# A change to a kernel

A Trainium2 kernel in raw Bass. Each change is traced through the code before it is run; then its result is given, and at the end why.

## The inputs

From the reference program:

~~~python
kernel_name = 'mk_adj_resnorm_d4_adj_r2_af9d91'
~~~

The reference program's inputs, by name, type and shape:

~~~text
x: float32 [64, 128, 128]
adj: float32 [64, 128, 128]
L0_gnn_W_rel: float32 [128, 128]
L0_gnn_b_rel: float32 [128]
L0_gnn_W_root: float32 [128, 128]
L0_gnn_ln_gamma: float32 [128]
L0_gnn_ln_beta: float32 [128]
L1_gnn_w_se: float32 [3, 128]
L1_gnn_b_se: float32 [3]
L1_gnn_conv1_w: float32 [128, 128, 1]
L1_gnn_bn1_g: float32 [128]
L1_gnn_bn1_b: float32 [128]
L1_gnn_bn1_m: float32 [128]
L1_gnn_bn1_v: float32 [128]
L1_gnn_conv2_w: float32 [128, 128, 17]
L1_gnn_bn2_g: float32 [128]
L1_gnn_bn2_b: float32 [128]
L1_gnn_bn2_m: float32 [128]
L1_gnn_bn2_v: float32 [128]
L1_gnn_w_msg: float32 [128, 128]
L1_gnn_b_msg: float32 [128]
L1_gnn_w_ih: float32 [384, 256]
L1_gnn_b_ih: float32 [384]
L1_gnn_w_hh: float32 [384, 128]
L1_gnn_b_hh: float32 [384]
L2_gnn_W0: float32 [256, 128]
L2_gnn_b0: float32 [256]
L2_gnn_W1: float32 [128, 256]
L2_gnn_b1: float32 [128]
L3_gnn_eps: float32 [1]
L3_gnn_W1: float32 [128, 256]
L3_gnn_b1: float32 [256]
L3_gnn_W2: float32 [256, 128]
L3_gnn_b2: float32 [128]
~~~

## The kernel

This version passes the check below. Parts that the changes do not touch are left out, as marked.

~~~python
from contextlib import ExitStack
import numpy as np
import concourse.bass as bass
from concourse import mybir
F32 = mybir.dt.float32
U32 = mybir.dt.uint32
ALU = mybir.AluOpType
ACT = mybir.ActivationFunctionType
X = mybir.AxisListType.X
B, N, D = 64, 128, 128
LEAF = 16
NL = N // LEAF
LQ = NL // 2
LEVELS = (32, 64, 128)
PANELS = ((0, 2), (2, 4)) + tuple((b0, 8) for b0 in range(6, N - 2, 8))
TILES = 4
SWEEPS = 40
ROOT_ITERS = 8
GB = 16
EPS = 2.0 ** -24
ROWS = ("w_keep", "w_new", "e_keep", "e_new", "pole", "weight", "z")
PLANES = (["ident", "iota", "above", "own", f"cut{LEVELS[0]}"] + [f"block{s}" for s in LEVELS]
# ... lines 23 to 29 stand in the diff
        out[f"cut{s}"] = c == (r // s) * s + s // 2 - 1 + (r % s >= s // 2)
    for s in range(7):
        h = 1 << s
        out[f"upper{s}"] = (r // (2 * h) == c // (2 * h)) & (r % (2 * h) < h) & (c % (2 * h) >= h)
    return np.stack([out[n] for n in PLANES], 1).astype(np.float32)
def leaf_consts():
    i = np.arange(LEAF)
    eye = np.eye(LEAF, dtype=np.float32)
    row = np.concatenate([i, i - 100, eye.ravel(), eye[::-1].ravel()]).astype(np.float32)
    return np.broadcast_to(row, (128, row.size)).copy()
# ... lines 40 to 47 left out
    def go(self, ins):
        self.n += 1
        ins.then_inc(self.sem, 1)
        return self.n
# ... lines 52 to 55 left out
        self.n = 0
def graph_net(nc, args, outs):
    ctx = ExitStack()
    with ctx:
        def sb(name, shape, dt=F32):
            return ctx.enter_context(nc.sbuf_tensor(name, shape, dt))
        def sem(name):
# ... lines 63 to 69 stand in the diff
        leaf_v_dram = scratch("leaf_v_dram", (B, NL, LEAF, LEAF))
        rows_dram = scratch("rows_dram", (B * len(ROWS) * N,))
        x2_dram = scratch("x2_dram", (B, N, D))
        vt_dram = scratch("vt_dram", (B, N, N))
        plane = sb("plane", [N, len(PLANES), N])
        big_a = sb("big_a", [128, N * N])
        big_b = sb("big_b", [128, N * N])
        small = sb("small", [128, 64])
        psum = ctx.enter_context(nc.psum_tensor("psum", [128, 8, 512], F32))
        pl = {n: plane[:, i, :] for i, n in enumerate(PLANES)}
        ident = pl["ident"]
# ... lines 81 to 85 left out
        adj_g = big_b[0:B, :].rearrange("g (i j) -> g i j", i=N)
        lap_g = big_a[0:B, :].rearrange("g (i j) -> g i j", i=N)
        iota_g = pl["iota"][0:B, :]
        HALF = N // 2
        PAIRS = 2 * 8
        AW = N + PAIRS
        SLOTS = B if TILES == 1 else 128
        SPAN, OWNED, MW = 128 // TILES, B // TILES, SLOTS // TILES
        a_at = 0
        def carve(*shape):
            nonlocal a_at
            size = int(np.prod(shape))
            flat = big_a[:, a_at:a_at + size]
            a_at += size
            names = " ".join("abcd"[:len(shape)])
            return flat.rearrange(f"p ({names}) -> p {names}", **dict(zip("abcd", shape)))
        anode = carve(B, AW)
# ... lines 103 to 113 stand in the diff
        gs_h = sb("gs", [128, 40])
        tri_g = sb("tri_g", [B, 3, N]) if TILES > 1 else tri_h[0:B]
        tri, tau_all, gvec, gs = tri_g[:, 0:2], tri_g[:, 2], gvec_h[0:B], gs_h[0:B]
        deg = sb("deg", [B, N])
        disq = sb("disq", [B, N])
        tau_k = sb("tau_k", [N, B])
        leafc = sb("leafc", [128, 2 * LEAF + 2 * LEAF * LEAF])
        lane_at = 0
        def lane(*shape):
            nonlocal lane_at
            size = int(np.prod(shape))
            flat = big_b[:, lane_at:lane_at + size]
            lane_at += size
# ... lines 127 to 129 left out
        l_tri = lane(2, LQ, LEAF)
        l_z = lane(LQ, LEAF, LEAF)
        l_t = lane(10, LQ, LEAF)
        l_seq = lane(4, LQ, LEAF)
        l_cs = lane(2, LQ, LEAF)
        l_s = lane(64, LQ)
        l_rot = lane(4, LQ, 2, LEAF)
# ... lines 137 to 143 stand in the diff
        g_ds = sb("g_ds", [B, N])
        g_zs = sb("g_zs", [B, N])
        g_on = sb("g_on", [B, N])
        g_rank = sb("g_rank", [B, N])
        g_rows = sb("g_rows", [B, len(ROWS), N])
        g_dall = sb("g_dall", [B, N])
        g_onout = sb("g_onout", [B, N])
# ... lines 151 to 159 left out
        tri_stored = sem("tri_stored")
# ... lines 161 to 166 left out
        def S(name):
            if name not in all_sem:
                all_sem[name] = sem(name)
            return all_sem[name]
# ... lines 171 to 173 left out
        def v_laplacian(v, st):
# ... lines 175 to 180 left out
            diag = big_b[0:B, ::N + 1]
            st(v.tensor_tensor(diag, diag, deg[:, :], ALU.subtract))
            st(v.tensor_tensor(adj_g, adj_g, over(disq[:, :], N, 2), ALU.mult))
            st(v.tensor_tensor(adj_g, adj_g, over(disq[:, :], N, 1), ALU.mult))
            st(v.tensor_tensor(lap_g, adj_g, adj_g.rearrange("g i j -> g j i"), ALU.add))
            st(v.tensor_scalar(adj_g, lap_g, -0.5, None, ALU.mult))
            v.sem_inc(S("lap_ready"), 1)
        def v_tridiagonal(v, st, lp):
# ... lines 189 to 197 stand in the diff
            vec = lambda i: gvec_h[0:SLOTS, i, :]
            col, stale, base, red, scaled, coef, junk = (vec(i) for i in range(7))
            own = pl["own"][0:SLOTS, 0:4]
# ... lines 201 to 207 stand in the diff
                n_x = lp.go(v.tensor_tensor_reduce(junk[:, x], col[:, x], col[:, x], 1.0, 0.0, ALU.mult, ALU.add, s2x))
                lp.go(v.tensor_copy(d_[:, k:k + 1], col[:, k:k + 1]))
                if j > 0:
                    lp.go(v.tensor_copy(P[:, k + 1:, 2 * j - 1], w_rows[0:SLOTS, (k - 1) % 4, k + 1:]))
                lp.after(n_x)
                v.scalar_tensor_tensor(s2, al, al, s2x, ALU.mult, ALU.add).then_inc(root_wanted, 1)
                lp.go(v.tensor_scalar(nz, s2x, 0.0, None, ALU.is_gt))
# ... lines 215 to 222 left out
                lp(v.scalar_tensor_tensor(t0, s2, t0, rt, ALU.mult, ALU.add))
                lp(v.scalar_tensor_tensor(t0, t0, t1, al, ALU.mult, ALU.subtract))
                n_b = lp.go(v.scalar_tensor_tensor(b1, t0, nnz, nz1, ALU.mult, ALU.add))
                n_e = lp.go(v.scalar_tensor_tensor(be, t0, nz, al, ALU.mult, ALU.add))
                lp.go(v.tensor_tensor(db, t0, nz, ALU.mult))
                lp.after(n_b)
                n_b = lp.go(v.reciprocal(b1, b1))
# ... lines 230 to 236 stand in the diff
                lp.after(n_e)
                lp(v.tensor_tensor(tau, bs, db, ALU.mult))
                n_h = lp.go(v.scalar_tensor_tensor(half_tau2, tau, 0.5, tau, ALU.mult, ALU.mult))
                lp.go(v.tensor_scalar(neg_tau, tau, -1.0, None, ALU.mult))
                lp.go(v.tensor_copy(tau_[:, k:k + 1], tau))
# ... lines 242 to 248 stand in the diff
                    if j:
                        lp.go(v.tensor_copy(coef[:, 0:many:2], P[:, k + 1, 1:many:2]))
                        lp(v.tensor_copy(coef[:, 1:many:2], P[:, k + 1, 0:many:2]))
                        lp(v.tensor_tensor(T[:, live, 0:many], P[:, live, 0:many], over(coef[:, 0:many], w, 1), ALU.mult))
                        lp(v.tensor_reduce(base[:, live], T[:, live, 0:many], X, ALU.add))
                    v.wait_ge(S("columns_ps"), TILES * (k_panel + 1))
                    if j:
# ... lines 256 to 261 stand in the diff
                y = psum[0:SLOTS, 0, 0:4 * (w + many)].rearrange("p (r n) -> p r n", r=4)
                if j:
                    dots = y[:, :, w:].rearrange("p r d -> p d r")
                    n_d = lp.go(v.tensor_tensor(part[:, 0:many, :], dots, over(own, many, 1), ALU.mult))
                n_y = lp.go(v.tensor_tensor(T[:, live, 0:4], y[:, :, 0:w].rearrange("p r n -> p n r"), over(own, w, 1), ALU.mult))
                if j:
                    lp.after(n_d)
                    lp(v.tensor_reduce(coef[:, 0:many], part[:, 0:many, :], X, ALU.add))
                    lp.go(v.tensor_tensor(T[:, live, 4:4 + many], P[:, live, 0:many], over(coef[:, 0:many], w, 1), ALU.mult))
                lp.after(lp.n)
                lp(v.tensor_reduce(red[:, live], T[:, live, 0:4 + many], X, ALU.add))
                n_p = lp.go(v.tensor_tensor_reduce(junk[:, live], red[:, live], vk, 1.0, 0.0, ALU.mult, ALU.add, pv))
                lp.go(v.tensor_scalar(scaled[:, live], red[:, live], neg_tau, None, ALU.mult))
# ... lines 275 to 281 stand in the diff
                if u < size - 1:
                    lp(v.tensor_tensor(base[:, live], base[:, live], wn, ALU.add))
                    lp(v.scalar_tensor_tensor(col[:, live], vk, wn[:, 0:1], base[:, live], ALU.mult, ALU.add))
            part = scan_part[0:SLOTS]
            for k_panel, (b0, size) in enumerate(PANELS):
                v.wait_ge(S("first_ps"), TILES * (k_panel + 1))
                lp(v.tensor_copy(col[:, b0:], psum[0:SLOTS, 1, b0:N]))
                for u in range(size):
                    reflect(b0 + u, u)
# ... lines 291 to 301 stand in the diff
            st(v.tensor_copy(e_[:, N - 2:N - 1], psum[0:SLOTS, 1, N - 1:N]))
            v.wait_ge(S("columns_ps"), TILES * (len(PANELS) + 1))
# ... lines 304 to 310 stand in the diff
            st(v.tensor_scalar(g1(20), g1(20), 1e-30, None, ALU.max))
            st(v.reciprocal(g1(21), g1(20)))
            st(v.tensor_scalar(tri[:, :, :], tri[:, :, :], g1(21), None, ALU.mult))
            st(v.scalar_tensor_tensor(gvec[:, 0, :], tri[:, 1, :], -1.0, tri[:, 1, :], ALU.mult, ALU.max))
            cut = gvec[:, 0, LEAF - 1:N - 1:LEAF]
            for dd in (tri[:, 0, LEAF - 1:N - 1:LEAF], tri[:, 0, LEAF:N:LEAF]):
                st(v.tensor_tensor(dd, dd, cut, ALU.subtract))
            st(v.tensor_copy(gvec[:, 5, :], tri[:, 1, :]))
            v.sem_inc(tri_ready, 1)
        def v_leaves(v, st, lp):
# ... lines 321 to 329 left out
            rows = lambda ap: over(ap, LQ, 1)
# ... lines 331 to 376 left out
            with v.Fori(0, SWEEPS) as sw:
# ... lines 378 to 382 left out
                lp(v.tensor_tensor(t16(2), rows(i16), per(lo), ALU.is_ge))
                lp(v.tensor_tensor(t16(3), t16(1), t16(2), ALU.is_lt))
                lp(v.tensor_tensor(t16(3), t16(3), rows(i16m), ALU.mult))
                lp(v.tensor_reduce(t0, t16(3), X, ALU.min))
                lp(v.tensor_scalar(lo, t0, 100.0, float(LEAF - 1), ALU.add, ALU.min))
                lp(v.tensor_tensor(t16(2), rows(i16), per(lo), ALU.is_ge))
                lp(v.tensor_tensor(t16(1), t16(1), t16(2), ALU.mult))
                lp(v.tensor_tensor(t16(1), t16(1), rows(i16m), ALU.mult))
                lp(v.tensor_reduce(t0, t16(1), X, ALU.min))
                lp(v.tensor_scalar(m, t0, 100.0, None, ALU.add))
                lp(v.tensor_tensor(t16(0), rows(i16), per(m), ALU.not_equal))
# ... lines 394 to 398 left out
                lp(v.tensor_tensor(oh, rows(i16), per(lo), ALU.is_equal))
# ... lines 400 to 432 left out
                lp.go(v.tensor_tensor(bbm, rows(i16), per(m), ALU.is_lt))
# ... lines 434 to 466 left out
                up, dn = slice(1, LEAF), slice(0, L1)
# ... lines 468 to 489 left out
                lp(v.tensor_tensor(kin, rows(i16), per(lo), ALU.is_ge))
                lp.go(v.tensor_tensor(t0, t2, t1, ALU.subtract))
                lp.go(v.scalar_tensor_tensor(ct, el, -2.0, ct, ALU.mult, ALU.mult))
                lp(v.tensor_tensor(t16(8), rows(i16), per(m), ALU.is_lt))
# ... lines 494 to 574 left out
        def p_rotate(p, lp):
            p.sem_inc(S("rotated"), 1)
            with p.Fori(0, SWEEPS) as sw:
                p.wait_ge(S("rotations_ready"), sw + 1)
                for i in reversed(range(LEAF - 1)):
                    pair = l_z[:, :, i:i + 2, :].rearrange("p q c r -> p q (c r)")
                    by_c, by_s = l_rot[:, 2 * (i % 2)], l_rot[:, 2 * (i % 2) + 1]
# ... lines 582 to 584 left out
                    lp(p.tensor_tensor(fl(by_s), pair, each(1), ALU.mult))
                    lp.go(p.tensor_tensor(l_z[:, :, i + 1, :], by_c[:, :, 1], by_s[:, :, 0], ALU.add))
                    lp(p.tensor_tensor(l_z[:, :, i, :], by_c[:, :, 0], by_s[:, :, 1], ALU.subtract))
# ... lines 588 to 596 left out
        row_tiles = big_a[:, 0:len(ROWS) * WIDE].rearrange("p (r w) -> p r w", r=len(ROWS))
        m_t, m_r, perm_w, deflate_w, sec_w, m_w = (slot(big_b, i) for i in range(6))
        perm, deflate, sec, w_full = full(perm_w), full(deflate_w), full(sec_w), full(m_w)
        mask_t = full(m_t)
        sc_w = big_a[0:B, 0:17 * N].rearrange("g (i n) -> g i n", n=N)
        scan_h = big_a[:, 17 * N:17 * N + 6 * 64].rearrange("p (i n) -> p i n", n=64)
        ms = sb("ms", [N, 30, B])
        col_names = ("rank", "pole", "weight", "on", "d", "zn", "dn")
        col = {n: cols[:, i, :] for i, n in enumerate(col_names)}
        def v_level_rows(v, st, lp, lev):
# ... lines 607 to 632 left out
            live, key = gvec[:, 1, :], gvec[:, 2, :]
            st(v.tensor_tensor(t, zb, over(rho, blk, 2), ALU.mult))
            st(v.scalar_tensor_tensor(gvec[:, 0, :], gvec[:, 0, :], -1.0, gvec[:, 0, :], ALU.mult, ALU.max))
            st(v.tensor_tensor(blocks(live), t, over(tol, blk, 2), ALU.is_gt))
            st(v.tensor_scalar(gvec[:, 0, :], live, -100.0, 100.0, ALU.mult, ALU.add))
            st(v.tensor_tensor(key, g_d[:, :], live, ALU.mult))
# ... lines 639 to 642 left out
            def side(count):
                nonlocal at_b
                at_b += count
                return big_b[:, at_b - count:at_b]
            d_j, z_j, rank_j, key_j, live_j = (side(width) for _ in range(5))
            d_i, rank_i, sorted_i, slot_i = (side(HALF) for _ in range(4))
            halves = [(slice(h * B, (h + 1) * B), slice(h * HALF, (h + 1) * HALF)) for h in range(2)]
            for part, cols_i in halves:
                cols_j = cols_i if nbl * blk == HALF else slice(0, N)
# ... lines 652 to 654 left out
                st.go(v.tensor_copy(live_j[part], live[:, cols_j]))
                st.go(v.tensor_copy(d_i[part], key[:, cols_i]))
                if blk > HALF:
                    st(v.tensor_copy(slot_i[part], pl["iota"][part, cols_i]))
                else:
                    st(v.tensor_copy(slot_i[part].rearrange("g (b i) -> g b i", i=il), over(pl["iota"][part, 0:il], nbl, 1)))
            pair = big_a[:, 0:HALF * blk].rearrange("g (b i j) -> g b i j", b=nbl, i=il)
            pair2 = big_b[:, 0:HALF * blk].rearrange("g (b i j) -> g b i j", b=nbl, i=il)
            inner = lambda ap: over(ap.rearrange("g (b j) -> g b j", b=nbl), il, 2)
            outer = lambda ap: over(ap.rearrange("g (b i) -> g b i", b=nbl), blk, 3)
            jota = over(over(pl["iota"][:, 0:blk], nbl, 1), il, 2)
# ... lines 666 to 700 left out
            st.go(v.tensor_scalar(apart, pl["iota"][0:B, :], 1000.0, 1000.0, ALU.mult, ALU.add))
# ... lines 702 to 707 left out
            tall = slice(0, nb * B) if wide else slice(0, B)
# ... lines 709 to 712 left out
            if wide:
                for b in range(nb):
                    half = slice(b * B, (b + 1) * B)
                    st.go(v.tensor_copy(r_far[half, 0, :], pd[:, b, :]))
                    st.go(v.tensor_copy(r_zk2[half, 0, :], zk2[:, b, :]))
                    st(v.tensor_copy(gs_h[half, 38:39], tol2[:, b:b + 1]))
            st(v.tensor_copy(r_q[:, :, 0], r_zk2[:, :, 0]))
            c = lambda i: sc_t[tall, i, 0:run_b[0]]
            dd_, t_, r_, rt, h_, x_, m_ = (c(i) for i in range(7))
            for k in range(1, blk):
                at = lambda ap: ap[:, :, k]
                bf = lambda ap: ap[:, :, k - 1]
                q0, zk = bf(r_q), at(r_zk2)
                n_t = lp.go(v.tensor_tensor(t_, q0, zk, ALU.add))
                n_d = lp.go(v.tensor_tensor(dd_, at(r_far), bf(r_far), ALU.subtract))
                if nb < 4:
                    lp.after(n_t)
                    n_h = lp.go(v.scalar_tensor_tensor(h_, t_, r_tol2, t_, ALU.mult, ALU.mult))
                    n_i = lp.go(v.reciprocal(rt, t_))
# ... lines 732 to 736 left out
                    lp(v.scalar_tensor_tensor(at(r_close), r_, dd_, h_, ALU.mult, ALU.is_lt))
                    lp.go(v.scalar_tensor_tensor(at(r_q), q0, at(r_close), zk, ALU.mult, ALU.add))
                    lp(v.scalar_tensor_tensor(at(r_far), x_, at(r_close), at(r_far), ALU.mult, ALU.subtract, reverse1=True))
                else:
                    n_r = lp.go(v.tensor_tensor(r_, q0, zk, ALU.mult))
                    lp.after(n_t)
                    n_h = lp.go(v.tensor_tensor(h_, t_, t_, ALU.mult))
                    n_i = lp.go(v.reciprocal(rt, t_))
# ... lines 745 to 753 left out
                    lp(v.tensor_tensor(at(r_close), r_, h_, ALU.is_lt))
                    lp(v.tensor_tensor(m_, at(r_close), q0, ALU.mult))
                    lp.go(v.tensor_tensor(at(r_q), m_, zk, ALU.add))
                    lp(v.tensor_tensor(x_, x_, m_, ALU.mult))
                    lp(v.tensor_tensor(at(r_far), at(r_far), x_, ALU.subtract))
                if k % 8 == 0 or k == blk - 1:
                    lp.rewind()
            if wide:
                for b in range(nb):
                    half = slice(b * B, (b + 1) * B)
                    for dst, src in ((pd, r_far), (pq, r_q)):
                        st.go(v.tensor_copy(dst[:, b, :], src[half, 0, :]))
                    st(v.tensor_copy(close[:, b, :], r_close[half, 0, :]))
# ... lines 767 to 812 left out
            p_row, w_row = g_rows[:, ROWS.index("pole"), :], g_rows[:, ROWS.index("weight"), :]
            st(v.tensor_tensor(w_row, g_rows[:, ROWS.index("z"), :], g_rows[:, ROWS.index("z"), :], ALU.mult))
            st(v.tensor_tensor(blocks(w_row), blocks(w_row), over(rho, blk, 2), ALU.mult))
# ... lines 816 to 822 left out
        def v_level_merge(v, st, lp, lev):
# ... lines 824 to 836 left out
            (gap, last, wsum, wn, right, org, wc, sgm, eta, fe, dfe, y0, dy, cc, aa, qq, num, den, t0, t1, on,
# ... lines 838 to 840 left out
            with v.Fori(0, nsolve) as i:
                cb = lambda n: col[n][:, bass.ds(i * gs_, gs_)]
# ... lines 843 to 881 left out
                lp(v.tensor_scalar(right, fe, -1.0, None, ALU.is_lt))
                lp(v.tensor_tensor(right, right, t0, ALU.mult))
                lp(v.tensor_tensor(right, right, on, ALU.mult))
                lp(v.tensor_tensor(org, right, gap, ALU.mult))
# ... lines 886 to 888 left out
                lp(v.tensor_tensor(t0, t0, right, ALU.mult))
                lp(v.tensor_tensor(wc, own_w, t0, ALU.add))
                lp(v.tensor_scalar(sgm, right, -2.0, 1.0, ALU.mult, ALU.add))
# ... lines 892 to 973 left out
            if not last_level:
                nxt = LEVELS[lev + 1]
                for h0 in range(0, N, nxt // 2):
                    rr = slice(h0, h0 + nxt // 2)
                    at_row = (h0 // nxt) * nxt + nxt // 2 - 1 + (h0 % nxt > 0)
                    st(v.tensor_copy(col["zn"][rr, :], vt[rr, :, at_row]))
            v.sem_inc(S("merged"), 1)
        def p_level(p, lp, lev):
# ... lines 982 to 984 left out
            with p.Fori(0, nsolve) as i:
                p.wait_ge(S("deflate_ready"), i + (SOLVES[lev] + 1))
                for u in range(subs):
                    p.wait_ge(S("perm_free"), i * subs + (NBATCH * lev + u + 1))
                    rank = col["rank"][:, bass.ds(i * gs_ + u * GB, GB)]
                    lp(p.tensor_copy(rank_c[:, :], rank))
                    lp(p.tensor_tensor(perm, over(pl["iota"], GB, 1), over(rank_c[:, :], N, 2), ALU.subtract))
# ... lines 992 to 1003 left out
        def tile4(big, at):
            return big[:, at * W4:(at + 1) * W4].rearrange("p (g n) -> p g n", g=FB)
        (xin, adjb, xm, sq4, hn, hT, adjT, hw, x1, x1T, xcT, e4, at4, msg, xnT, nn4, x2o) = (tile4(big_a, i) for i in range(17))
        hp = big_a[:, 17 * W4:17 * W4 + FB * (N + 16)].rearrange("p (g n) -> p g n", g=FB)
        rz = big_b[:, 0:2 * W4].rearrange("p (g n) -> p g n", g=FB)
        auT, au2T = big_b[0:5, 2 * W4:3 * W4], big_b[0:5, 3 * W4:4 * W4]
        (vhT, vts, vh, ut, nmat, ns, ycur, yT, mm4, ct, c2t, u4, vf, aggT, hT0, hT1, o4, x3, hT3, out4) = (
            tile4(big_b, 4 + i) for i in range(20))
# ... lines 1012 to 1014 left out
        vt_flat = vt[:, :, :].rearrange("p g n -> p (g n)")
# ... lines 1016 to 1023 left out
        at = 0
        def wcut(width):
            nonlocal at
            at += width
            return wsb[:, at - width:at]
# ... lines 1029 to 1110 left out
        def a_front(a):
# ... lines 1112 to 1114 left out
            with a.Fori(0, NF) as i:
# ... lines 1116 to 1120 left out
                a.copy(flat(hT), psum[:, 0, :]).then_inc(S("hT_ready"), 1)
                a.wait_ge(S("hw_ps"), i + 1)
                a.copy(flat(hw), psum[:, 2, :]).then_inc(S("hw_ready"), 1)
                root(4)
                a.wait_ge(S("x1T_ps"), i + 1)
                a.copy(flat(x1T), psum[:, 4, :]).then_inc(S("x1T_ready"), 1)
# ... lines 1127 to 1129 left out
                a.copy(auT, psum[0:5, 0, :]).then_inc(S("auT_ready"), 1)
# ... lines 1131 to 1135 left out
                a.copy(flat(xnT), psum[:, 0, :]).then_inc(S("xn_ready"), 1)
# ... lines 1137 to 1141 left out
        def transposes(t, bank, src, ready, parts=N):
            for g in range(FB):
                ins = t.transpose(psum[0:parts, bank, g * N:(g + 1) * N], src(g), ident)
            ins.then_inc(ready, 1)
        def pg(bank, g):
            return psum[:, bank, g * N:(g + 1) * N]
        def t_front(t):
            t.wait_ge(S("front_ready"), 1)
            with t.Fori(0, NF) as i:
# ... lines 1151 to 1176 left out
                for bank, src in ((0, au), (1, au2)):
                    for g in range(FB):
                        ins = t.transpose(psum[0:5, bank, g * N:(g + 1) * N], src[:, g, 0:5], ident)
# ... lines 1180 to 1200 left out
                for g in range(FB):
                    bank = psum[:, 4 + g, :]
                    wi = w_ih.rearrange("p (h n) -> p h n", h=2)
                    for a, b, terms in ((0, 256, 3), (256, 384, 2), (384, 512, 1)):
                        if terms >= 2:
                            t.matmul(bank[:, a:b], xcT[:, g, :], wi[:, 0, a:b], start=True, stop=False)
                            t.matmul(bank[:, a:b], xnT[:, g, :], wi[:, 1, a:b], start=False, stop=False)
                        if terms != 2:
                            wa = w_hh[:, a:b] if terms == 3 else w_hh[:, 256:384]
                            t.matmul(bank[:, a:b], x1T[:, g, :], wa, start=terms == 1, stop=False)
                        ins = t.matmul(bank[:, a:b], ones[:, :], b_g[:, a:b], start=False, stop=True)
                ins.then_inc(S("gates_ps"), 1)
        def v_tail(v, st, lp):
            v.sem_inc(S("out_ready"), 1)
            v.sem_inc(S("out_stored"), 16)
            with v.Fori(0, NF) as i:
                tk = over(tau_k[:, bass.ds(i * FB, FB)], N, 2)
                v.wait_ge(S("tail_in"), i * 48 + 48)
                v.tensor_tensor(vhT, vhT, over(pl["above"], FB, 1), ALU.mult).then_inc(S("vhT_ready"), 1)
# ... lines 1220 to 1222 left out
                lp(v.tensor_scalar(sq4[:, 0, :], ident, eps1, None, ALU.mult))
                lp(v.tensor_tensor(adjT, adjT, over(sq4[:, 0, :], FB, 1), ALU.add))
                lp(v.tensor_copy(ycur, over(ident, FB, 1)))
                lp(v.tensor_copy(yT, over(ident, FB, 1)))
# ... lines 1227 to 1248 left out
        def a_tail(a):
            with a.Fori(0, NF) as i:
# ... lines 1251 to 1254 left out
                a.copy(vts, vt[:, bass.ds(i * FB, FB), :]).then_inc(S("vts_ready"), 1)
                a.wait_ge(S("vh_ps"), i + 1)
                a.copy(flat(ut), psum[:, 1, :]).then_inc(S("ut_ready"), 1)
                for s in range(7):
                    a.wait_ge(S("ly_ps"), i * 7 + (s + 1))
                    a.copy(flat(mm4), psum[:, 4, :]).then_inc(S("ly_ready"), 1)
                    if s < 6:
                        a.wait_ge(S("yT_ps"), i * 6 + (s + 1))
                        a.copy(flat(yT), psum[:, 6, :]).then_inc(S("yT_ready"), 1)
                a.wait_ge(S("c2_ps"), i + 1)
                a.copy(flat(c2t), psum[:, 1, :]).then_inc(S("c2_ready"), 1)
                a.wait_ge(S("vf_ps"), i + 1)
                a.copy(flat(vf), psum[:, 3, :]).then_inc(S("vf_ready"), 1)
                a.wait_ge(S("aggT_ps"), i + 1)
                a.copy(flat(aggT), psum[:, 4, :]).then_inc(S("aggT_ready"), 1)
# ... lines 1270 to 1274 left out
                a.copy(flat(hT3), psum[:, 1, :]).then_inc(S("h3_ready"), 1)
# ... lines 1276 to 1279 left out
        def t_tail(t):
            with t.Fori(0, NF) as i:
# ... lines 1282 to 1285 left out
                for bank, src in ((0, vhT), (1, vts), (2, adjb)):
                    for g in range(FB):
                        ins = t.transpose(pg(bank, g), src[:, g, :], ident)
# ... lines 1289 to 1342 left out
                t.wait_ge(S("h3_ready"), i + 1)
                t.matmul(psum[:, 2, :], w3a[:, 0:D], flat(hT3), start=True, stop=True)
                t.matmul(psum[:, 3, :], w3a[:, D:2 * D], flat(hT3), start=True, stop=True).then_inc(S("hid3_ps"), 1)
                t.wait_ge(S("hid3_ready"), i * 2 + 2)
                for g in range(FB):
                    t.matmul(pg(4, g), hT0[:, g, :], w3b[:, 0:D], start=True, stop=False)
                    t.matmul(pg(4, g), hT1[:, g, :], w3b[:, D:2 * D], start=False, stop=False)
# ... lines 1350 to 1372 stand in the diff
                if k_panel:
                    t.wait_ge(S("w_column"), b0)
                    t.wait_ge(S("update_read"), 16 * k_panel)
                else:
                    t.wait_ge(S("tri_started"), 1)
# ... lines 1378 to 1399 stand in the diff
                        t.wait_ge(S("v_column"), k)
                    wide = N - k - 1 + 2 * u
                    for q in range(PER):
                        for i in range(TILES):
                            g = 4 * (i * PER + q)
                            ins = t.matmul(psum[i * SPAN:i * SPAN + MW, 0, 0:4 * wide], v_masked[:, i, q * MW:(q + 1) * MW],
                                           anode[:, g:g + 4, k + 1:N + 2 * u], start=q == 0, stop=q == PER - 1)
                            if q == PER - 1:
                                ins.then_inc(S("matvec_ps"), 1)
                    t.wait_ge(S("w_row"), k + 1)
# ... lines 1410 to 1423 stand in the diff
            v_front(v, st, lp)
            v.wait_ge(S("x2_stored"), 16 * NF + 16)
            v.sem_inc(S("front_done"), 1)
            v_laplacian(v, st)
            v_tridiagonal(v, st, lp)
            v_leaves(v, st, lp)
            v.wait_ge(leaves_in, 16 * (NL + 1))
            v.wait_ge(S("tri_ps"), 1)
            st(v.tensor_copy(tau_k[:, :], psum[:, 3, 0:B]))
            for b in range(NBATCH):
                bs = slice(b * GB, (b + 1) * GB)
                st(v.tensor_tensor(mask_t, vt[:, bs, :], over(pl[f"cut{LEVELS[0]}"], GB, 1), ALU.mult))
                st(v.tensor_reduce(col["zn"][:, bs], mask_t, X, ALU.add))
# ... lines 1437 to 1444 left out
        def _(a):
# ... lines 1446 to 1460 left out
            vt_at = lambda g0: vt[:, bass.ds(g0, GB), :]
            for lev, blk in enumerate(LEVELS):
# ... lines 1463 to 1465 left out
                with a.Fori(0, NSOLVE[lev]) as i:
                    for u in range(subs):
                        a.wait_ge(S("w_ps"), i * subs + (NBATCH * lev + u + 1))
                        a.copy(m_w, pall(0)).then_inc(S("w_copied"), 1)
# ... lines 1470 to 1476 left out
                    for u in range(subs):
                        a.wait_ge(S("sec_ps"), i * subs + (NBATCH * lev + u + 1))
                        a.copy(m_w, pall(0)).then_inc(S("secT_copied"), 1)
# ... lines 1480 to 1485 left out
        def _(t):
# ... lines 1487 to 1490 left out
            t.transpose(psum[:, 3, 0:B], tau_all[:, :], ident[0:B, 0:B]).then_inc(S("tri_ps"), 1)
            t.sem_inc(S("perm_free"), 1)
            t.sem_inc(S("sec_free"), 1)
            for lev, blk in enumerate(LEVELS):
                t.wait_ge(S("merged"), lev + 1)
                t.transpose(psum[0:B, 0, 0:N], col["dn"], ident)
                t.transpose(psum[0:B, 1, 0:N], col["zn"], ident).then_inc(S("to_graph"), 1)
                t.wait_ge(S("rows_ready"), lev + 1)
                for n, (name, src) in enumerate(NODE_COLS):
                    ins = t.transpose(psum[:, 2, n * B:(n + 1) * B], src(), ident[0:B, 0:B])
                ins.then_inc(S("to_node"), 1)
                t.wait_ge(S("to_node_read"), lev + 1)
                bank = lambda b, g: psum[:, b + g // 4, (g % 4) * N:(g % 4 + 1) * N]
                subs = GS[lev] // GB
                with t.Fori(0, NSOLVE[lev]) as i:
                    one = lambda g: vt[:, bass.ds(g, 1), :].rearrange("p o n -> p (o n)")
                    for u in range(subs):
                        done = NBATCH * lev + u + 1
                        t.wait_ge(S("perm_ready"), i * subs + done)
                        for g in range(GB):
                            ins = t.matmul(bank(0, g), perm[:, g, :], one(i * GS[lev] + u * GB + g), start=True, stop=True)
                        ins.then_inc(S("w_ps"), 1)
                        t.wait_ge(S("w_copied"), i * subs + done)
                        for g in range(GB):
                            ins = t.matmul(bank(4, g), deflate[:, g, :], w_full[:, g, :], start=True, stop=True)
# ... lines 1516 to 1520 left out
                    for u in range(subs):
                        done = NBATCH * lev + u + 1
                        t.wait_ge(S("sec_ready"), i * subs + done)
                        for g in range(GB):
                            ins = t.transpose(bank(0, g), sec[:, g, :], ident)
# ... lines 1526 to 1528 left out
                            t.sem_inc(S("sec_free"), 1)
                        for g in range(GB):
                            ins = t.matmul(bank(4, g), w_full[:, g, :], one(i * GS[lev] + u * GB + g), start=True, stop=True)
                        ins.then_inc(S("vn_ps"), 1)
                        t.wait_ge(S("vt_new"), i * subs + done)
                    t.sem_inc(S("perm_free"), 1)
                    t.sem_inc(S("sec_free"), 1)
            t_tail(t)
# ... lines 1537 to 1550 stand in the diff
            p_rotate(p, pool_lp)
            p.sem_inc(S("deflate_spread"), 1)
            for lev in range(len(LEVELS)):
                p_level(p, pool_lp, lev)
        @block.sync
        def _(sy):
            sy.dma_start(plane[:, :, :], A["planes"]).then_inc(consts_in, 16)
            sy.dma_start(leafc[:, :], A["leaf_consts"]).then_inc(consts_in, 16)
# ... lines 1559 to 1587 left out
                sy.dma_start(x2d[:, bass.ds(i * FB, FB), :], x2o).then_inc(S("x2_stored"), 16)
            sy.wait_ge(S("x2_ready"), NF + 1)
            sy.dma_start(x2d[:, B - FB:, :], x2o).then_inc(S("x2_stored"), 16)
            sy.wait_ge(S("x2_stored"), NF * 16 + 16)
            sy.wait_ge(S("front_done"), 1)
            sy.dma_start(big_b[0:B, :], A["adj"].rearrange("g i j -> g (i j)")).then_inc(adj_g_in, 16)
            sy.wait_ge(S("lap_ready"), 1)
            sy.dma_start(lap_dram, adj_g).then_inc(S("lap_stored"), 16)
# ... lines 1596 to 1632 stand in the diff
            sy.wait_ge(leaves_ready, 1)
            sy.dma_start(leaf_d_dram.rearrange("g (h w) -> (g h) w", h=2), l_arr[:, 0].rearrange("p q i -> p (q i)"))\
                .then_inc(leaves_stored, 16)
            sy.dma_start(leaf_v_dram.rearrange("g (h q) c r -> (g h) (q c r)", h=2),
                         l_z.rearrange("p q c r -> p (q c r)")).then_inc(leaves_stored, 16)
            sy.wait_ge(leaves_stored, 32)
            sy.wait_ge(vt_cleared, 1)
            for b in range(NL):
                rr = slice(b * LEAF, (b + 1) * LEAF)
                sy.dma_start(vt[rr, :, rr], leaf_v_dram[:, b].rearrange("g c r -> c g r")).then_inc(leaves_in, 16)
            sy.dma_start(col["dn"], leaf_d_dram.rearrange("g n -> n g"), allow_slow_non_contiguous=True).then_inc(leaves_in, 16)
            for lev in range(len(LEVELS)):
                sy.wait_ge(S("rows_ready"), lev + 1)
                nb, blk = N // LEVELS[lev], LEVELS[lev]
                stored = rows_dram.rearrange("(b r g n) -> g r b n", b=nb, r=len(ROWS), g=B)
                for b in range(nb):
                    sy.dma_start(stored[:, :, b, :], g_rows[:, :, b * blk:(b + 1) * blk]).then_inc(S("rows_stored"), 16)
                sy.wait_ge(S("rows_stored"), 16 * sum(N // x for x in LEVELS[:lev + 1]))
                sy.wait_ge(S("merged"), lev + 1)
                with sy.Fori(0, NSOLVE[lev]) as i:
                    for kinds, free, came in ((slice(0, 4), "deflate_spread", "scan_rows_in"),
                                              (slice(4, len(ROWS)), "solved", "pole_rows_in")):
                        sy.wait_ge(S(free), i + (SOLVES[lev] + 1))
                        of_block = rows_dram.rearrange("(b r g n) -> b r g n", b=nb, r=len(ROWS), g=B)
                        for b in range(nb):
                            rr = slice(b * blk, (b + 1) * blk)
                            src = of_block[b][kinds, bass.ds(i * GS[lev], GS[lev]), :]
# ... lines 1660 to 1666 stand in the diff
            sy.dma_start(xin, x2d[:, 0:FB, :]).then_inc(S("tail_in"), 16)
            with sy.Fori(0, NF - 1) as i:
                sy.wait_ge(S("vh_ps"), i + 1)
                sy.dma_start(adjb, ad[:, bass.ds(i * FB + FB, FB), :]).then_inc(S("tail_in"), 16)
                sy.wait_ge(S("vc_ps"), i + 1)
                sy.dma_start(vhT, vd[:, bass.ds(i * FB + FB, FB), :]).then_inc(S("tail_in"), 16)
                sy.wait_ge(S("x3_ready"), i + 1)
# ... lines 1674 to 1708 left out
~~~

## The check

Each version is built for the chip and then run in the instruction-level simulator with its race detector on. The run must end, and the outputs must be finite and agree with the reference within bounds. A version can fail by a data race, a semaphore race, a deadlock, NaN or inf, wrong values, a read of memory that it has not written, or a refusal by the build. The simulator fills memory that was never written with NaN and refuses most reads of bytes that still belong to an earlier tile.

## Change 1, to the kernel above

~~~diff
--- before.py
+++ after.py
@@ -23,7 +23,7 @@
           + [f"{n}{s}" for s in LEVELS for n in ("diag", "super")] + [f"upper{s}" for s in range(7)])
 def planes():
     r, c = np.arange(N)[:, None], np.arange(N)[None, :]
-    out = {"ident": r == c, "iota": c + 0 * r, "above": c > r, "own": r % 4 == c}
+    out = {"ident": r == c, "iota": c + 0 * r, "above": c > r, "own": r // 2 % 4 == c}
     for s in LEVELS:
         out[f"block{s}"] = r // s == c // s
         out[f"diag{s}"], out[f"super{s}"] = c == r % s, c == r % s - 1
@@ -63,7 +63,7 @@
             return ctx.enter_context(nc.semaphore(name))
         def scratch(name, shape):
             return nc.dram_tensor(name, shape, F32, kind="Internal").ap()
-        pairs_dram = scratch("pairs_dram", (B, N, 3, N))
+        pairs_dram = scratch("pairs_dram", (N, 2, B, N))
         lap_dram = scratch("lap_dram", (B, N, N))
         tri_dram = scratch("tri_dram", (2, B, N))
         leaf_d_dram = scratch("leaf_d_dram", (B, N))
@@ -103,11 +103,12 @@
         past = carve(N, PAIRS)
         terms = carve(N, 4 + PAIRS)
         PER = 16 // TILES
-        v_masked = carve(TILES, PER * (MW + 4))
-        left = carve(8, N)
+        carve(AW)
+        v_masked = carve(TILES, PER * (MW + 8))
         w_rows = sb("w_rows", [128, 4, N])
         scan_part = sb("dot_parts", [128, PAIRS, 4])
-        v_rows = big_b.rearrange("p (k n) -> p k n", n=N)
+        VR = 8
+        v_rows = big_b[:, 0:VR * N].rearrange("p (k n) -> p k n", n=N)
         tri_h = sb("tri", [128, 3, N])
         tau_h = tri_h[:, 2, :]
         gvec_h = sb("gvec", [128, 7, N])
@@ -137,7 +138,7 @@
         l_h = lane(LQ, 6 * LEAF)
         l_bz = lane(2, LQ, LEAF)
         vt = sb("vt", [N, B, N])
-        right = vt.rearrange("p (q e) n -> p q e n", e=8)
+        left, right = vt[:, 0:16, :], vt[:, 16:32, :]
         cols = sb("cols", [N, 8, B])
         g_d = sb("g_d", [B, N])
         g_z = sb("g_z", [B, N])
@@ -189,9 +190,6 @@
             st(v.memset(tri_h[:, :, :], 0.0))
             st(v.memset(w_rows[:, :, :], 0.0))
             st(v.memset(gs_h[:, 0:1], 1e-30))
-            if TILES > 1:
-                for bank in (1, 2, 3):
-                    st(v.memset(psum[:, bank, :], 0.0))
             v.sem_inc(S("tri_started"), 1)
             h1 = lambda i: gs_h[0:SLOTS, i:i + 1]
             s2x, s2, rt, nz, nnz, nz1, t1, t0, be, db, b1, tau, pv, a2, half_tau2, neg_tau, bs = (h1(i) for i in range(1, 18))
@@ -201,7 +199,10 @@
             V = v_rows[0:SLOTS]
             P, T = past[0:SLOTS], terms[0:SLOTS]
             d_, e_, tau_ = (tri_h[0:SLOTS, i, :] for i in range(3))
-            v.wait_ge(S("rows_zero"), 1)
+            v.wait_ge(S("lap_stored"), 16)
+            st(v.memset(v_rows[:, :, :], 0.0))
+            st(v.memset(v_rows[:, 0, 1:2], 1.0))
+            v.sem_inc(S("rows_zero"), 1)
             def reflect(k, j):
                 x = slice(k + 2, N)
                 al = col[:, k + 1:k + 2]
@@ -230,7 +231,7 @@
                 lp.after(n_e)
                 n_e = lp.go(v.scalar_tensor_tensor(bs, be, 0.0, be, ALU.is_equal, ALU.add))
                 lp.after(n_b)
-                v.tensor_scalar(V[:, k, x], col[:, x], b1, None, ALU.mult).then_inc(S("v_row"), 1)
+                v.tensor_scalar(V[:, k % VR, x], col[:, x], b1, None, ALU.mult).then_inc(S("v_row"), 1)
                 lp.after(n_e)
                 n_e = lp.go(v.reciprocal(bs, bs))
                 lp.go(v.tensor_copy(e_[:, k:k + 1], be))
@@ -242,7 +243,7 @@
             def advance(k, u, size):
                 j, w = u, N - k - 1
                 live = slice(k + 1, N)
-                vk = V[:, k, live]
+                vk = V[:, k % VR, live]
                 many = 2 * j
                 if u < size - 1:
                     stale_col = psum[0:SLOTS, 2 + (u + 1) // 4, (u + 1) % 4 * N + k + 1:(u + 1) % 4 * N + N]
@@ -256,6 +257,13 @@
                         lp(v.tensor_tensor(base[:, live], base[:, live], stale_col, ALU.add))
                     else:
                         lp(v.tensor_copy(base[:, live], stale_col))
+                if k >= VR - 1:
+                    v.wait_ge(S("v_stored"), 16 * (k - VR + 2))
+                if k == VR - 3:
+                    v.wait_ge(S("ends_stored"), 16)
+                if k < N - 3:
+                    lp.go(v.memset(V[:, (k + 1) % VR, max(k + 2 - VR, 0):k + 2], 0.0))
+                    lp.go(v.memset(V[:, (k + 1) % VR, k + 2:k + 3], 1.0))
                 v.wait_ge(S("v_row"), k + 1)
                 lp(v.tensor_copy(P[:, live, 2 * j], vk))
                 v.wait_ge(S("matvec_ps"), (k + 1) * TILES)
@@ -275,7 +283,7 @@
                 lp.after(n_p)
                 lp(v.tensor_tensor(a2, pv, half_tau2, ALU.mult))
                 if k >= 4:
-                    v.wait_ge(S("w_stored"), (k - 3) * 16 * TILES)
+                    v.wait_ge(S("w_stored"), (k - 3) * 16)
                 wn = w_rows[0:SLOTS, k % 4, live]
                 v.scalar_tensor_tensor(wn, vk, a2, scaled[:, live], ALU.mult, ALU.add).then_inc(S("w_row"), 1)
                 v.wait_ge(S("w_row"), k + 1)
@@ -291,11 +299,12 @@
                     advance(b0 + u, u, size)
                     lp.rewind()
                 b1_ = b0 + size
-                for q in range(16):
-                    v.wait_ge(S("update_ps"), 16 * k_panel + q + 1)
-                    trailing = anode[:, q % 2 * 32:q % 2 * 32 + 32, b1_:N].rearrange("p (e q) n -> p e q n", q=8)[:, :, q // 2, :]
-                    upd = psum[:, 4 + q % 4, 0:4 * (N - b1_)].rearrange("p (e n) -> p e n", e=4)
-                    v.tensor_tensor(trailing, trailing, upd, ALU.add).then_inc(S("update_read"), 1)
+                for c in range(4):
+                    for s in range(4):
+                        v.wait_ge(S(f"update_ps{s}"), 4 * k_panel + c + 1)
+                        trailing = anode[:, 16 * c:16 * c + 16, b1_:N].rearrange("p (q s) n -> p q s n", s=4)[:, :, s, :]
+                        upd = psum[:, 4 + s, 0:4 * (N - b1_)].rearrange("p (q n) -> p q n", q=4)
+                        v.tensor_tensor(trailing, trailing, upd, ALU.add).then_inc(S("update_read"), 1)
             v.wait_ge(S("update_read"), 16 * len(PANELS))
             v.wait_ge(S("first_ps"), TILES * (len(PANELS) + 1))
             st(v.tensor_copy(d_[:, N - 2:N - 1], psum[0:SLOTS, 1, N - 2:N - 1]))
@@ -304,7 +313,7 @@
             st(v.tensor_copy(d_[:, N - 1:N], psum[0:SLOTS, 2, 2 * N - 1:2 * N]))
             if TILES > 1:
                 v.sem_inc(S("tri_slots"), 1)
-                v.wait_ge(S("tri_in"), 16 * TILES)
+                v.wait_ge(S("tri_in"), 16)
             big2 = gvec[:, 0:2, :]
             st(v.scalar_tensor_tensor(big2, tri[:, :, :], -1.0, tri[:, :, :], ALU.mult, ALU.max))
             st(v.tensor_reduce(g1(20), big2.rearrange("g a n -> g (a n)"), X, ALU.max))
@@ -1350,23 +1359,22 @@
                     ins = t.matmul(pg(4, g), ones[:, :], b_o3, start=False, stop=True)
                 ins.then_inc(S("gin_ps"), 1)
         WEIGHT_DMAS = 24
-        pair_cols = lambda t_, n: t_[:, :].rearrange("p (t s) n -> p t s n", t=TILES)[:, :, :, n]
         def a_tridiagonal(a):
-            slots_v = psum[:, 1, 0:SLOTS].rearrange("p (t s) -> p t s", t=TILES)[:, :, 0:OWNED]
-            slots_w = psum[:, 1, N:N + SLOTS].rearrange("p (t s) -> p t s", t=TILES)[:, :, 0:OWNED]
-            of_own = v_masked.rearrange("p t (q m) -> p t q m", q=PER)[:, :, :, 0:4]
+            slots_v = psum[:, 1, 0:SLOTS:2]
+            slots_w = psum[:, 1, N:N + SLOTS:2]
+            of_own = v_masked.rearrange("p t (q m) -> p t q m", q=PER)[:, :, :, 0:8:2]
             a.wait_ge(S("tri_started"), 1)
-            a.wait_ge(S("masks_zero"), 3)
+            a.wait_ge(S("masks_zero"), 1)
             for b0, size in PANELS:
                 for u in range(size):
                     k = b0 + u
                     a.wait_ge(root_wanted, k + 2)
                     a.activation(gs_h[0:SLOTS, 3:4], gs_h[0:SLOTS, 2:3], ACT.Sqrt, bias=gs_h[0:SLOTS, 0:1]).then_inc(root_ready, 1)
                     a.wait_ge(S("v_node_ps"), k + 1)
-                    a.copy(of_own, slots_v.rearrange("p t (q r) -> p t q r", r=4)).then_inc(S("v_weights"), 1)
-                    a.copy(pair_cols(anode, N + 2 * u + 1), slots_v).then_inc(S("v_column"), 1)
+                    a.copy(of_own, slots_v.rearrange("p (t q r) -> p t q r", q=4, r=4)).then_inc(S("v_weights"), 1)
+                    a.copy(anode[:, :, N + 2 * u + 1], slots_v).then_inc(S("v_column"), 1)
                     a.wait_ge(S("w_node_ps"), k + 1)
-                    a.copy(pair_cols(anode, N + 2 * u), slots_w).then_inc(S("w_column"), 1)
+                    a.copy(anode[:, :, N + 2 * u], slots_w).then_inc(S("w_column"), 1)
         def t_tridiagonal(t):
             whole = pl["ident"][0:SLOTS, 0:SLOTS]
             for k_panel, (b0, size) in enumerate(PANELS + ((N - 2, 2),)):
@@ -1378,22 +1386,18 @@
                     t.wait_ge(S("anode_in"), 16)
                 for u in range(size):
                     bank, at = (2 + u // 4, u % 4 * N) if u else (1, 0)
-                    if TILES == 1:
-                        ins = t.transpose(psum[0:SLOTS, bank, at:at + N], anode[:, :, b0 + u], ident)
-                    else:
-                        for i in range(TILES):
-                            ins = t.matmul(psum[i * SPAN:i * SPAN + OWNED, bank, at:at + N],
-                                           anode[:, i * OWNED:(i + 1) * OWNED, b0 + u], ident, start=True, stop=True)
-                            if u in (0, size - 1):
-                                ins.then_inc(S("columns_ps" if u else "first_ps"), 1)
-                    if TILES == 1 and u in (0, size - 1):
-                        ins.then_inc(S("columns_ps" if u else "first_ps"), 1)
+                    for i in range(TILES):
+                        first = i * OWNED * AW + b0 + u
+                        ins = t.matmul(psum[i * SPAN:(i + 1) * SPAN, bank, at:at + N],
+                                       big_a[:, first:first + SPAN * AW // 2:AW // 2], ident, start=True, stop=True)
+                        if u in (0, size - 1):
+                            ins.then_inc(S("columns_ps" if u else "first_ps"), 1)
                 if k_panel == len(PANELS):
                     break
                 for u in range(size):
                     k = b0 + u
                     t.wait_ge(S("v_row"), k + 1)
-                    t.transpose(psum[:, 1, 0:SLOTS], v_rows[0:SLOTS, k, :], whole).then_inc(S("v_node_ps"), 1)
+                    t.transpose(psum[:, 1, 0:SLOTS], v_rows[0:SLOTS, k % VR, :], whole).then_inc(S("v_node_ps"), 1)
                     t.wait_ge(S("v_weights"), k + 1)
                     if k:
                         t.wait_ge(S("w_column"), k)
@@ -1410,14 +1414,19 @@
                     t.wait_ge(S("v_column"), k + 1)
                     t.transpose(psum[:, 1, N:N + SLOTS], w_rows[0:SLOTS, k % 4, :], whole).then_inc(S("w_node_ps"), 1)
                 b1 = b0 + size
-                t.wait_ge(S("left_in"), 32 * b1)
-                t.wait_ge(S("right_in"), 16 * 8 * b1)
-                for q in range(16):
-                    if q >= 4 or k_panel:
-                        t.wait_ge(S("update_read"), 16 * k_panel + max(q - 3, 0))
-                    half = q % 2 * 4
-                    t.matmul(psum[:, 4 + q % 4, 0:4 * (N - b1)], left[:, q // 2, :],
-                             right[:, q // 2, half:half + 4, b1:N], start=True, stop=True).then_inc(S("update_ps"), 1)
+                t.wait_ge(S("rows_in"), 64 * b1)
+                w = N - b1
+                for c in range(4):
+                    for s in range(4):
+                        if c or k_panel:
+                            t.wait_ge(S("update_read"), 16 * k_panel + 4 * (c - 1) + s + 1)
+                    for q in range(4):
+                        for s in range(4):
+                            rows = slice(32 * s, 32 * s + 2 * size)
+                            ins = t.matmul(psum[:, 4 + s, q * w:q * w + w], left[rows, 4 * c + q, :],
+                                           right[rows, 4 * c + q, b1:N], start=True, stop=True)
+                            if q == 3:
+                                ins.then_inc(S(f"update_ps{s}"), 1)
         @block.vector
         def _(v):
             st, lp = Steps(v, vstep), Steps(v, vloop)
@@ -1537,14 +1546,8 @@
         @block.gpsimd
         def _(p):
             p.wait_ge(S("front_done"), 1)
-            p.memset(right, 0.0).then_inc(S("masks_zero"), 1)
             p.wait_ge(S("lap_ready"), 1)
-            p.memset(left[:, :, :], 0.0).then_inc(S("masks_zero"), 1)
             p.memset(v_masked[:, :, :], 0.0).then_inc(S("masks_zero"), 1)
-            p.wait_ge(S("lap_stored"), 16)
-            p.memset(v_rows[:, :, :], 0.0).then_inc(S("rows_step"), 1)
-            p.wait_ge(S("rows_step"), 1)
-            p.memset(big_b[:, 1:N * (N - 1):N + 1], 1.0).then_inc(S("rows_zero"), 1)
             p.wait_ge(tri_ready, 1)
             p.memset(vt[:, :, :], 0.0).then_inc(vt_cleared, 1)
             pool_lp = Steps(p, S("pool_loop_step"))
@@ -1596,37 +1599,26 @@
             sy.wait_ge(S("lap_stored"), 16)
             sy.dma_start(anode[:, :, 0:N], lap_dram.rearrange("g i j -> i g j")).then_inc(S("anode_in"), 16)
             sy.wait_ge(S("rows_zero"), 1)
-            sy.wait_ge(S("masks_zero"), 3)
-            tiles = [(slice(i * SPAN, i * SPAN + OWNED), slice(i * OWNED, (i + 1) * OWNED)) for i in range(TILES)]
-            for slots, graphs in tiles:
-                sy.dma_start(pairs_dram[graphs, N - 2:, 0, :], v_rows[slots, N - 2:, :]).then_inc(tri_stored, 16)
-            by_e = pairs_dram.rearrange("(e q) k c n -> e q k c n", q=8)
+            sy.dma_start(pairs_dram[N - 2:, 0].rearrange("k g n -> g k n"), v_rows[0::2, VR - 2:, :]).then_inc(S("ends_stored"), 16)
             for k_panel, (b0, size) in enumerate(PANELS):
                 for u in range(size):
                     k = b0 + u
-                    sy.wait_ge(S("v_row"), k + 1)
-                    for slots, graphs in tiles:
-                        for c in (0, 2):
-                            sy.dma_start(pairs_dram[graphs, k, c, :], v_rows[slots, k, :]).then_inc(S("v_stored"), 16)
-                    sy.wait_ge(S("w_row"), k + 1)
-                    for slots, graphs in tiles:
-                        sy.dma_start(pairs_dram[graphs, k, 1, :], w_rows[slots, k % 4, :]).then_inc(S("w_stored"), 16)
-                    sy.wait_ge(S("v_stored"), 32 * TILES * (k + 1))
-                    sy.wait_ge(S("w_stored"), 16 * TILES * (k + 1))
+                    by_s = pairs_dram[k].rearrange("c (q s) n -> c s q n", s=4)
                     if u == 0 and k_panel:
-                        sy.wait_ge(S("update_ps"), 16 * k_panel)
-                    for c in range(2):
-                        sy.dma_start(left[2 * u + c::PAIRS, :, :], by_e[:, :, k, c, :]).then_inc(S("left_in"), 16)
-                    for e in range(8):
-                        sy.dma_start(right[e * PAIRS + 2 * u:e * PAIRS + 2 * u + 2, :, e, :],
-                                     by_e[e, :, k, 1:3, :].rearrange("q c n -> c q n")).then_inc(S("right_in"), 16)
+                        for s in range(4):
+                            sy.wait_ge(S(f"update_ps{s}"), 4 * k_panel)
+                    for c, row, stored in ((0, v_rows[0::2, k % VR, :], "v"), (1, w_rows[0::2, k % 4, :], "w")):
+                        sy.wait_ge(S(f"{stored}_row"), k + 1)
+                        sy.dma_start(pairs_dram[k, c], row).then_inc(S(f"{stored}_stored"), 16)
+                        sy.wait_ge(S(f"{stored}_stored"), 16 * (k + 1))
+                        for side, r in ((left, 2 * u + c), (right, 2 * u + 1 - c)):
+                            sy.dma_start(side[r::32, :, :], by_s[c]).then_inc(S("rows_in"), 16)
             if TILES > 1:
                 sy.wait_ge(S("tri_slots"), 1)
-                for slots, graphs in tiles:
-                    sy.dma_start(tri_g[graphs], tri_h[slots]).then_inc(S("tri_in"), 16)
+                sy.dma_start(tri_g[:, :, :], tri_h[0::2]).then_inc(S("tri_in"), 16)
             sy.wait_ge(tri_ready, 1)
             sy.dma_start(tri_dram.rearrange("a g n -> g a n"), tri[:, :, :]).then_inc(tri_stored, 16)
-            sy.wait_ge(tri_stored, 16 * (1 + TILES))
+            sy.wait_ge(tri_stored, 16)
             lanes = tri_dram.rearrange("a g (h w) -> a (g h) w", h=2)
             for a in range(2):
                 sy.dma_start(l_tri[:, a].rearrange("p q i -> p (q i)"), lanes[a]).then_inc(lanes_in, 16)
@@ -1660,7 +1652,7 @@
                             sy.dma_start(row_tiles[rr, kinds, :].rearrange("p r (g n) -> p r g n", n=blk),
                                          src.unsqueeze(0).broadcast_to([blk, src.shape[0], GS[lev], blk])).then_inc(S(came), 16)
             sy.wait_ge(S("eig_done"), 1)
-            vd = pairs_dram[:, :, 0, :].rearrange("g k n -> k g n")
+            vd = pairs_dram[:, 0]
             od = outs["out"].rearrange("g n c -> n g c")
             sy.dma_start(adjb, ad[:, 0:FB, :]).then_inc(S("tail_in"), 16)
             sy.dma_start(vhT, vd[:, 0:FB, :]).then_inc(S("tail_in"), 16)
~~~

### Trace

1. The hunks in order.
   - `own` plane: `r // 2 % 4 == c`.
   - `pairs_dram` becomes (N, 2, B, N).
   - `left` leaves big_a for vt[:, 0:16]. A filler `carve(AW)` appears, `v_masked` rows widen to PER*(MW+8), and `v_rows` becomes an 8-row ring in big_b.
   - `right` is vt[:, 16:32].
   - The memsets of PSUM banks 1 to 3 go.
   - VectorE clears `v_rows` and raises `rows_zero`.
   - Rows are indexed k % VR, with refill memsets and waits on `v_stored` and `ends_stored`.
   - The `w_stored` wait is 16 per row.
   - The trailing update is regrouped under `update_ps0` to `update_ps3`.
   - `tri_in` falls to 16.
   - ACT slot views take stride 2.
   - Column matmuls use a 32-wide stationary of step AW//2. Update matmuls use four row groups.
   - GpSimd drops four memsets.
   - Sync DMAs are rewritten, with `rows_in` as the semaphore of the loads into `left` and `right`. `vd` follows.

2. Slots. Constants: SLOTS=128, SPAN=32, OWNED=16, MW=32, PER=4, AW=144. For tile i, `first = i*16*144 + b0 + u`, step 72, 32 columns. Even column 2m is anode[:, 16i+m, b0+u], so graph g sits at slot 2g. All 32 rows of each tile are written, which replaces the deleted PSUM memsets. `tri_h[0::2]`, `psum[:, 1, 0:SLOTS:2]` and `v_rows[0::2]` use the same map.

3. What do the odd slots read? Column 2m+1 lies at g*144 + 72 + k. For k < 56 it is column k+72 of the same graph, filled by `anode_in`. For k from 56 to 71 it is a pair column (128 to 143); earlier panels of size 8 wrote all 16, and PE waits `w_column` >= b0. For k >= 72 it is the next graph's column k-72. Finite in each case.

4. The last odd slot, 127, overruns: 6912 + 31*72 + k = 9144 + k, which reaches 9216 at k=72 and 9271 at k=127. That is `past` rows 0 to 3. Are they written? Partitions 0 to 63 were covered by `lap_g`. Partitions 64 to 127 have `hp`, big_a[:, 8704:9280], from the front. Offsets there are column 80 to 135 of its fourth group. VectorE writes to P row 3 reach only columns 0 to 2, so k=123 to 127 rest on `hp` columns 131 to 135. The lines filling `hp` are left out. All addresses are inside big_a, and any bad value would enter only output row 127, which is not an owned slot. This stays a residual doubt.
   P writes on rows 0 to 3 happen at k <= 2, many handshakes before the reads at k >= 72, so no race arises.

5. Does an odd slot disturb an even one? `of_own` takes positions 40q + {0,2,4,6}; the window for q begins at 32q, giving local column 8q+2r. Neighbour q+1 starts at 40+8q, outside 32; neighbour q-1 ends at 8q-34, at most -10. So odd stationary columns are zero from the `v_masked` memset, and y is zero there. `own` selects local//2 % 4 = r for slot 8q+2r, matching anode[:, g:g+4] with g = 4*(4i+q). The ACT copies read only even PSUM columns. Transposes move each slot to its own column. The odd side stays separate for finite data.

6. The ring. Row k needs zeros to k, one at k+1, and scaled values from k+2. At advance(k), slot (k+1)%8 holds row k-7: zeros to k-7, one at k-6. The memset clears max(k-6, 0) to k+1 and sets k+2 to one. For k=7 the slot is 0, range 1 to 8, one at 9. For k=124 it prepares row 125, the last; `k < N - 3` stops there. Row 0 gets its one from `v_rows[:, 0, 1:2]`.

7. Is reuse ordered? At k=7 the wait is `v_stored` 16, i.e. row 0 stored; in general 16*(k-6) covers row k-7. Sync waits 16*(k+1) before another v store, so no two v stores share the count. PE has read row k-7 before `matvec_ps` reached it. Slots 6 and 7 are stored as the two zero end rows, and k=5 waits `ends_stored` before slot 6 is touched. The end DMA is [64, 2, 128] on both sides. The two memsets are counted by `lp.go`, and the following `lp(v.tensor_copy(P...))` completes a later count before the next `v_row` is raised. The body of `Steps` is only partly printed; its use here is as in the neighbours.

8. Start-up. VectorE waits `lap_stored` 16 before clearing big_b, so the store from `adj_g` has finished. `rows_zero` then frees sync. GpSimd's `v_masked` clear waits `lap_ready`, after `lap_g` was last read; columns 13968 to 14608 stay clear of anode. ACT waits `masks_zero` 1, the one remaining increment. big_a total 9216+2048+2560+144+640 = 14608, below 16384.

9. Rows to operands. `pairs_dram[k]` split as (q s) gives g = 4q+s; `side[r::32]` is four partitions by 16 by 128, matching `by_s[c]`. Left gets v at 2u and w at 2u+1, right the reverse, so the product is vw' + wv'. K rows 32s to 32s+2*size are all written by the panel (4 rows for size 2, 16 for size 8), so the removed zero fills of `left` and `right` are not needed. The DMA reads DRAM only after the matching stored count. Per k, four DMAs give 64; PE waits 64*b1, the exact total, because the next panel's loads wait for `update_ps`.

10. Update PSUM. Row group s writes only bank 4+s. The Trainium skill's PSUM page forbids two row tiles in one bank at once; here they have separate banks. 4w is at most 504 columns. `start=True` clears has_written bits for the bank and not data, so the four q blocks survive. For c=1 PE waits 16*k_panel + s + 1, so the four reads of c=0 are done; for c=0 at k_panel>0 the last is 16*k_panel. VectorE reads bank 4+s after count 4*k_panel + c + 1; the increment is on q=3, and the skill's TensorE page says matmuls complete in program order. Graph 16c+4q+s agrees with `trailing`. Start partition 96 for a 32-row group is listed as a legal tile position.

11. Cycle? Sync at panel start waits `update_ps{s}` 4*k_panel. PE needs previous rows only, plus VectorE's reads. VectorE at k=b0 needs w row k-4 (`w_stored` 16*(k-3)) and v row k-7, both in the previous panel. At k=6, first of its panel, w row 2 suffices. No loop closes. Overwriting `left` waits all four counts, so PE has finished with it.

12. ACT rewriting pair columns: it waits `v_node_ps`, issued after the panel's column matmuls, and PE matmuls finish in order, so the new pair-column reads of step 3 are safe. Trailing writes are fenced by `update_read` 16*k_panel before the next columns.

13. End. `tri_in` 16 is one DMA, `tri_stored` 16 one store. `vd = pairs_dram[:, 0]` is k, g, n, with rows 126 and 127 from the end store, finished before `eig_done` through VectorE's wait. The vt clear follows `tri_ready`, after the last update was read.

14. Weighing: indices, counts and bank use close. The riskiest access is the half-row stride of step 4 through `past`; addresses and order close, while the initial contents of five `hp` columns rest on unprinted lines and touch only slot 127. The forecast is a pass, with NaN or an unwritten read there as the main remaining way to fail.

Verdict before the run: it passes the check (chance of passing: 75 in 100).

### Result

The version passed the check. It also gave the right result on a Trainium2 chip.

## Why change 1 passed

A near version produced NaN or inf:

~~~text
NonfiniteError: pairs_dram has 1024 nan elements, 1.5625%
~~~

From that version to this one:

~~~diff
--- before.py
+++ after.py
@@ -203,4 +203,5 @@
             st(v.memset(v_rows[:, :, :], 0.0))
             st(v.memset(v_rows[:, 0, 1:2], 1.0))
+            v.sem_inc(S("rows_zero"), 1)
             def reflect(k, j):
                 x = slice(k + 2, N)
@@ -259,4 +260,6 @@
                 if k >= VR - 1:
                     v.wait_ge(S("v_stored"), 16 * (k - VR + 2))
+                if k == VR - 3:
+                    v.wait_ge(S("ends_stored"), 16)
                 if k < N - 3:
                     lp.go(v.memset(V[:, (k + 1) % VR, max(k + 2 - VR, 0):k + 2], 0.0))
@@ -1596,4 +1599,6 @@
             sy.wait_ge(S("lap_stored"), 16)
             sy.dma_start(anode[:, :, 0:N], lap_dram.rearrange("g i j -> i g j")).then_inc(S("anode_in"), 16)
+            sy.wait_ge(S("rows_zero"), 1)
+            sy.dma_start(pairs_dram[N - 2:, 0].rearrange("k g n -> g k n"), v_rows[0::2, VR - 2:, :]).then_inc(S("ends_stored"), 16)
             for k_panel, (b0, size) in enumerate(PANELS):
                 for u in range(size):
~~~

The reflector ring holds only eight rows, so rows 126 and 127 of the `pairs_dram` v plane are no longer the tail of a full-length `v_rows`. No reflector writes them, since `PANELS` ends at k = 125. One line supplies them: `sy.dma_start(pairs_dram[N - 2:, 0].rearrange("k g n -> g k n"), v_rows[0::2, VR - 2:, :])`, which stores ring rows 6 and 7 while they are still zero.

Two orderings keep it right. VectorE raises `rows_zero` after both start memsets. At k = 5 it waits `ends_stored` 16 before the memset of slot 6; slot 7 follows at k = 6.

The near version lacks the store and both orderings. Its message gives 1024 elements as 1.5625%, so 65536 elements were tested. That is `vd[:, 0:FB, :]` with FB = 4 (`hp` at 17*W4 = 8704 gives W4 = 512): 128 * 4 * 128 = 65536, with 2 * 4 * 128 = 1024 in the two missing rows. The failing access is therefore likely the first `vhT` load, though the message names only the tensor. The rule is the checker's stated one: memory never written is filled with NaN.

The trace in hindsight. Steps 7 and 13 decided the real risk: the end rows are stored before slot 6 is touched, and `vd` reads them. Steps 4 and 14 are false in extent: "k=123 to 127 rest on `hp`" and "five `hp` columns". On partitions 64 to 127 the overrun reads 56 elements, k = 72 to 127. Early P writes cover only row 1 column 0 and rows 2 and 3 columns 0 to 2, seven in all, so 49 rest on `hp`. That step rested on left-out lines; the pass settles that the run met no harmful unwritten value there. Step 7's use of `Steps` also rested partly on left-out lines. The other counts agree when recounted, including 14608, 64 per k and 16*(k-6).

To carry over. When a full-length buffer shrinks to a ring, list the rows that only its initial fill supplied to a later DRAM read. Check that they are still stored, after the clear and before the ring slot is reused.
